# A change to a kernel

A Trainium2 kernel in Tile for eight cores. Each change is traced through the code before it is run; then its result is given, and at the end why.

## The inputs

From the reference program:

~~~python
kernel_name = 'mk_macaron_d1_jaxref_r4_82be6f'
~~~

The reference program's inputs, by name, type and shape, before any split over the cores:

~~~text
L0_attn_x: bfloat16 [16, 1024, 256]
L0_attn_W_qkv: bfloat16 [256, 768]
L0_attn_b_qkv: bfloat16 [768]
L0_attn_W_out: bfloat16 [256, 256]
L0_attn_b_out: bfloat16 [256]
L0_ffn_slot_init: bfloat16 [64, 256]
L0_ffn_w1: bfloat16 [512, 128]
L0_ffn_b1: bfloat16 [128]
L0_ffn_w2: bfloat16 [128, 64]
L0_ffn_b2: bfloat16 [64]
L0_ffn_tau: bfloat16 [1]
L0_ffn_Wih: bfloat16 [768, 256]
L0_ffn_Whh: bfloat16 [768, 256]
L0_ffn_bih: bfloat16 [768]
L0_ffn_bhh: bfloat16 [768]
L0_ffn_wq: bfloat16 [256, 64]
L0_ffn_bq: bfloat16 [64]
L0_ffn_wk: bfloat16 [256, 64]
L0_ffn_bk: bfloat16 [64]
L0_ffn_wv: bfloat16 [256, 256]
L0_ffn_bv: bfloat16 [256]
L0_ffn_ln_g: bfloat16 [256]
L0_ffn_ln_b: bfloat16 [256]
L0_ffn_wvp: bfloat16 [256, 256]
L0_ffn_bvp: bfloat16 [256]
L0_ffn_wo: bfloat16 [256, 256]
L0_ffn_bo: bfloat16 [256]
~~~

## The kernel

This version passes the check below.

~~~python
import concourse.bass as bass
import concourse.tile as tile
from concourse import mybir
F32 = mybir.dt.float32
BF = mybir.dt.bfloat16
I32 = mybir.dt.int32
AF = mybir.ActivationFunctionType
OP = mybir.AluOpType
AX = mybir.AxisListType
NT = 8
D = 256
EPS = 1e-5
PE, PEH, HELD = "pe", "peh", "held"
BG_SHARE = 740.0
GROUPS = [list(range(8))]
def input_shard_spec():
    return {"L0_attn_x": (("core_a", "core_b", "hbm"), None, None)}
def bc(ap, n):
    return ap.unsqueeze(len(ap.shape)).to_broadcast(list(ap.shape) + [n])
class K:
    def __init__(self, tc, ins, outs, pools):
        self.tc, self.nc, self.out = tc, tc.nc, outs[0]
        self.ins = {k: v[tuple(slice(None) for _ in v.shape)] for k, v in ins.items()}
        self.__dict__.update(pools)
        self.wide = True
        self.rr = 0
        self.ev_rr = 0
        self.cost = 0
        self.last_pe = None
        self.order = mybir.DependencyInfo(mybir.DependencyClass.NoSync, mybir.DependencyReason.DATA)
    def P(self, shape, dt=F32):
        if self.wide:
            which = "msoss"[self.rr % 5]
            self.rr += 1
        else:
            which = "m"
        full = {"m": 512, "o": 512, "s": 1024}[which]
        pool = {"m": self.pm, "o": self.po, "s": self.ps}[which]
        n = 1
        for s in shape[1:]:
            n *= s
        if dt == BF:
            t = pool.tile([128, 2 * full], BF, name="p" + which, tag="p" + which)
        else:
            t = pool.tile([128, full], F32, name="p" + which, tag="p" + which)
        ap = t[0:shape[0], 0:n]
        if len(shape) == 3:
            ap = ap.rearrange("p (a b) -> p a b", b=shape[2])
        elif len(shape) == 4:
            ap = ap.rearrange("p (a b c) -> p a b c", b=shape[2], c=shape[3])
        return ap
    def gap(self, n):
        if not self.wide:
            for _ in range(n):
                yield
    def copy(self, out, in_, eng=None):
        if eng is None:
            eng = "v"
            if self.wide:
                self.ev_rr += 1
                eng = "av"[self.ev_rr % 2]
        if eng == "a":
            self.nc.scalar.copy(out, in_)
        else:
            self.nc.vector.tensor_copy(out, in_)
    def chain(self, m):
        if self.wide:
            self.last_pe = None
            return
        if self.last_pe is not None:
            self.tc.add_manual_dep(m.ins, self.last_pe.ins.name, self.order, reason="program order")
        self.last_pe = m
    def tr(self, out, in_, ident):
        self.cost += 115
        self.chain(self.nc.tensor.transpose(out, in_, ident))
    def mm(self, out, lhsT, rhs, start, stop, skip=False):
        n = 1
        for d in rhs.shape[1:]:
            n *= d
        self.cost += max(n * 0.84, 56) + 4
        self.chain(self.nc.tensor.matmul(out, lhsT, rhs, start=start, stop=stop, skip_group_check=skip))
    def load(self):
        nc, ins, c = self.nc, self.ins, self.const
        I = lambda n: ins["L0_ffn_" + n]
        self.idf = c.tile([128, 128], F32, name="idf")
        nc.gpsimd.memset(self.idf[:], 1.0)
        nc.gpsimd.affine_select(out=self.idf[:], in_=self.idf[:], pattern=[[-1, 128]], base=0,
                                channel_multiplier=1, compare_op=OP.is_equal, fill=0.0)
        self.id = c.tile([128, 128], BF, name="id")
        nc.vector.tensor_copy(self.id[:], self.idf[:])
        self.xin = [c.tile([128, NT, D], BF, name=f"x{b}") for b in range(2)]
        xs = ins["L0_attn_x"]
        x0 = xs[0].rearrange("(p n) d -> p n d", n=NT)
        g, s, a = nc.gpsimd, nc.sync, nc.scalar
        s.dma_start(out=self.xin[0][:, 0:4, :], in_=x0[:, 0:4, :])
        a.dma_start(out=self.xin[0][:, 4:8, :], in_=x0[:, 4:8, :])
        def chunks(name, ap, cols, eng):
            t = c.tile([128, 2, cols], BF, name=name)
            eng.dma_start(out=t[:], in_=ap.rearrange("(c p) f -> p c f", p=128))
            return t
        def col(name, ap, n, eng):
            t = c.tile([128, n], BF, name=name)
            eng.dma_start(out=t[:], in_=ap.rearrange("(c p) -> p c", p=128))
            return t
        def row(name, ap, n, eng):
            t = c.tile([1, n], BF, name=name)
            eng.dma_start(out=t[:], in_=ap.unsqueeze(0))
            return t
        w1 = I("w1")
        self.S = c.tile([64, 256], BF, name="S")
        s.dma_start(out=self.S[:], in_=I("slot_init"))
        self.w1b = chunks("w1b", w1[256:512, :], 128, a)
        self.w1a = chunks("w1a", w1[0:256, :], 128, s)
        self.b1c = col("b1c", I("b1"), 1, a)
        self.w2 = c.tile([128, 64], BF, name="w2")
        s.dma_start(out=self.w2[:], in_=I("w2"))
        self.b2r = row("b2r", I("b2"), 64, a)
        self.tau = c.tile([128, 1], BF, name="tau")
        a.dma_start(out=self.tau[:], in_=I("tau").unsqueeze(0).to_broadcast([128, 1]))
        self.wih0 = c.tile([128, 6, 256], BF, name="wih0")
        s.dma_start(out=self.wih0[:], in_=I("Wih").rearrange("(c p) f -> p c f", p=128))
        self.whh0 = c.tile([128, 6, 256], BF, name="whh0")
        a.dma_start(out=self.whh0[:], in_=I("Whh").rearrange("(c p) f -> p c f", p=128))
        self.bihr = row("bihr", I("bih"), 768, s)
        self.bhhr = row("bhhr", I("bhh"), 768, g)
        self.wvp = chunks("wvp", I("wvp"), 256, s)
        self.wv = chunks("wv", I("wv"), 256, a)
        self.wo = chunks("wo", I("wo"), 256, s)
        self.gc = col("gc", I("ln_g"), 2, g)
        self.wq = chunks("wq", I("wq"), 64, s)
        self.wk = chunks("wk", I("wk"), 64, a)
        self.bqk = c.tile([64, 2], BF, name="bqk")
        g.dma_start(out=self.bqk[:, 0:1], in_=I("bq").unsqueeze(1))
        g.dma_start(out=self.bqk[:, 1:2], in_=I("bk").unsqueeze(1))
        self.bvc = col("bvc", I("bv"), 2, s)
        self.bvr = row("bvr", I("bv"), 256, s)
        self.bc_ = col("lbc", I("ln_b"), 2, g)
        self.bvpc = col("bvpc", I("bvp"), 2, s)
        self.bor = row("bor", I("bo"), 256, s)
        self.wqkv = chunks("wqkv", ins["L0_attn_W_qkv"], 768, s)
        bqkv = ins["L0_attn_b_qkv"]
        self.bqc = col("bqc", bqkv[0:256], 2, s)
        self.wout0 = chunks("wout0", ins["L0_attn_W_out"], 256, s)
        self.bvac = col("bvac", bqkv[512:768], 2, s)
        self.boutr = row("boutr", ins["L0_attn_b_out"], 256, s)
        s.dma_start(out=self.xin[1][:], in_=xs[1].rearrange("(p n) d -> p n d", n=NT))
    def prep_early(self):
        nc, c = self.nc, self.const
        self.ones = c.tile([128, 128], BF, name="ones")
        nc.vector.memset(self.ones[:], 1.0)
        self.hp = c.tile([128, 1024], F32, name="hp")
        o64 = c.tile([64, 1], BF, name="o64")
        nc.vector.memset(o64[:], 1.0 / 64)
        p = self.P([128, 2])
        for k in range(2):
            self.mm(p[:, k:k + 1], self.S[:, k * 128:(k + 1) * 128], o64[:], True, True)
        sm = c.tile([128, 2], BF, name="sm")
        nc.vector.tensor_copy(sm[:], p)
        p = self.P([128, 1])
        for k in range(2):
            self.mm(p, self.w1b[:, k, :], sm[:, k:k + 1], k == 0, k == 1)
        self.hb = c.tile([128, 1], F32, name="hb")
        nc.vector.tensor_tensor(self.hb[:], p, self.b1c[:], OP.add)
        ta = c.tile([128, 1], F32, name="ta")
        nt = c.tile([128, 1], F32, name="nt")
        nc.vector.tensor_scalar(nt[:], self.tau[:], -1.0, None, OP.mult)
        nc.vector.tensor_tensor(ta[:], self.tau[:], nt[:], OP.max)
        nc.vector.tensor_scalar(ta[:], ta[:], 0.1, None, OP.add)
        self.rs = c.tile([128, 1], F32, name="rs")
        nc.vector.reciprocal(self.rs[:], ta[:])
    def prep_slots(self):
        nc, c = self.nc, self.const
        yield
        self.ST = c.tile([128, 2, 64], BF, name="ST")
        p = self.P([128, 2, 64], BF)
        for k in range(2):
            nc.tensor.transpose(p[:, k, :], self.S[:, k * 128:(k + 1) * 128], self.id[0:64, 0:64])
        self.copy(self.ST[:], p)
        self.wihT = c.tile([128, 2, 768], BF, name="wihT")
        self.whhT = c.tile([128, 2, 768], BF, name="whhT")
        for src, dst in ((self.wih0, self.wihT), (self.whh0, self.whhT)):
            for k in range(2):
                p = self.P([128, 6, 128], BF)
                for j in range(6):
                    nc.tensor.transpose(p[:, j, :], src[:, j, k * 128:(k + 1) * 128], self.id[:])
                self.copy(dst[:, k, :], p.rearrange("p a b -> p (a b)"), "a")
                yield
        p = self.P([128, 2, 64])
        for j in range(2):
            cs = slice(512 + j * 128, 640 + j * 128)
            self.mm(p[:, j, :], self.whhT[:, 0, cs], self.ST[:, 0, :], True, False)
            self.mm(p[:, j, :], self.whhT[:, 1, cs], self.ST[:, 1, :], False, False)
            self.mm(p[:, j, :], self.bhhr[:, cs], self.ones[0:1, 0:64], False, True)
        self.hn = c.tile([128, 2, 64], F32, name="hn")
        nc.vector.tensor_scalar(self.hn[:], p, 0.5, None, OP.mult)
        yield
        self.gh = c.tile([128, 6, 64], BF, name="gh")
        p = self.P([128, 6, 64])
        for j in range(6):
            cs = slice(j * 128, (j + 1) * 128)
            self.mm(p[:, j, :], self.bihr[:, cs], self.ones[0:1, 0:64], True, j >= 4)
            if j < 4:
                self.mm(p[:, j, :], self.whhT[:, 0, cs], self.ST[:, 0, :], False, False)
                self.mm(p[:, j, :], self.whhT[:, 1, cs], self.ST[:, 1, :], False, False)
                self.mm(p[:, j, :], self.bhhr[:, cs], self.ones[0:1, 0:64], False, True)
        self.copy(self.gh[:], p, "a")
        yield
        tr = {}
        for name, src in (("wvpT", self.wvp), ("wvT", self.wv)):
            t = c.tile([128, 2, 256], BF, name=name)
            p = self.P([128, 2, 2, 128], BF)
            for k in range(2):
                for j in range(2):
                    nc.tensor.transpose(p[:, j, k, :], src[:, k, j * 128:(j + 1) * 128], self.id[:])
            self.copy(t[:], p.rearrange("p a b c -> p a (b c)"), "a")
            tr[name] = t
            yield
        w2o = c.tile([128, 2, 256], BF, name="w2o")
        M = c.tile([128, 2, 256], BF, name="M")
        gf = c.tile([128, 2], F32, name="gf")
        nc.vector.tensor_copy(gf[:], self.gc[:])
        p = self.P([128, 2, 256])
        for j in range(2):
            for k in range(2):
                self.mm(p[:, j, :], tr["wvpT"][:, k, j * 128:(j + 1) * 128], self.wo[:, k, :], k == 0, k == 1)
        self.copy(w2o[:], p, "a")
        for j in range(2):
            nc.vector.tensor_scalar(M[:, j, :], p[:, j, :], gf[:, j:j + 1], None, OP.mult)
        yield
        cen = c.tile([128, 2, 128], BF, name="cen")
        nc.vector.memset(cen[:, 1, :], -1.0 / 256)
        nc.vector.tensor_scalar(cen[:, 0, :], self.id[:], -1.0 / 256, None, OP.add)
        p = self.P([128, 2, 256])
        for j in range(2):
            for k in range(2):
                self.mm(p[:, j, :], cen[:, 0 if j == k else 1, :], M[:, k, :], k == 0, k == 1)
        self.IM = c.tile([128, 2, 512], BF, name="IM")
        nc.gpsimd.memset(self.IM[:], 0.0)
        for j in range(2):
            nc.vector.tensor_copy(self.IM[:, j, j * 128:(j + 1) * 128], self.id[:])
        nc.scalar.mul(self.IM[:, :, 256:512], p, 0.5)
        yield
        self.WV = c.tile([128, 2, 512], BF, name="WV")
        nc.vector.tensor_copy(self.WV[:, :, 0:256], self.wv[:])
        p = self.P([128, 2, 256])
        for j in range(2):
            for k in range(2):
                self.mm(p[:, j, :], tr["wvT"][:, k, j * 128:(j + 1) * 128], self.IM[:, k, 256:512], k == 0, k == 1)
        self.copy(self.WV[:, :, 256:512], p, "a")
        yield
        self.bvv = c.tile([1, 512], BF, name="bvv")
        nc.vector.tensor_copy(self.bvv[:, 0:256], self.bvr[:])
        p = self.P([1, 256])
        for k in range(2):
            self.mm(p, self.bvc[:, k:k + 1], self.IM[:, k, 256:512], k == 0, k == 1)
        self.copy(self.bvv[:, 256:512], p, "a")
        yield
        rep = c.tile([128, 4, 64], BF, name="rep")
        nc.vector.tensor_copy(rep[:, 0:2, :], bc(self.bc_[:], 64))
        nc.vector.tensor_copy(rep[:, 2:4, :], bc(self.bvpc[:], 64))
        p = self.P([64, 256])
        for k in range(2):
            self.mm(p, rep[:, k, :], w2o[:, k, :], k == 0, False)
            self.mm(p, rep[:, 2 + k, :], self.wo[:, k, :], False, False)
        self.mm(p, self.ones[0:1, 0:64], self.bor[:], False, True)
        self.cc = c.tile([64, 256], F32, name="cc")
        nc.vector.tensor_scalar(self.cc[:], p, 0.5, None, OP.mult)
        self.bqkf = c.tile([64, 2], F32, name="bqkf")
        nc.vector.tensor_copy(self.bqkf[:], self.bqk[:])
        yield
    def prep_attn(self):
        nc, c = self.nc, self.const
        self.mask = c.tile([128, 2], F32, name="mask")
        v = self.idf[:].rearrange("p (r a e) -> p a r e", a=2, e=16)
        for a in range(2):
            nc.vector.tensor_reduce(self.mask[:, a:a + 1], v[:, a], AX.XY, OP.add)
        self.bqcf = c.tile([128, 2], F32, name="bqcf")
        nc.vector.tensor_copy(self.bqcf[:], self.bqc[:])
        self.bqm = c.tile([128, 2, 2], F32, name="bqm")
        for a in range(2):
            nc.vector.tensor_scalar(self.bqm[:, :, a], self.bqc[:], self.mask[:, a:a + 1], None, OP.mult)
        self.wout = c.tile([128, 2, 256], BF, name="wout")
        nc.vector.tensor_scalar(self.wout[:], self.wout0[:], 1.0 / 16, None, OP.mult)
        bva = c.tile([128, 2, 128], BF, name="bva")
        nc.vector.tensor_copy(bva[:], bc(self.bvac[:], 128))
        p = self.P([128, 256])
        for k in range(2):
            self.mm(p, bva[:, k, :], self.wout[:, k, :], k == 0, False)
        self.mm(p, self.ones[0:1, :], self.boutr[:], False, True)
        self.bor2 = c.tile([128, 256], F32, name="bor2")
        self.copy(self.bor2[:], p, "a")
        yield
    def ln(self, x, n0, n1, xn, ctx):
        nc, w = self.nc, self.work
        k = n1 - n0
        st = w.tile([128, k, 6], F32, name="st6x")
        mv = w.tile([128, k, 2], F32, name="mv")
        for i in range(k):
            nc.vector.bn_stats(st[:, i, :], x[:, n0 + i, :])
            nc.vector.bn_aggr(mv[:, i, :], st[:, i, :])
            if self.wide or i % 2:
                yield
        r = self.rsqrt(mv[:, :, 1], [128, k])
        yield
        if self.wide:
            nb = w.tile([128, k], F32, name="nb")
            nc.vector.scalar_tensor_tensor(nb[:], mv[:, :, 0], -1.0, r[:], OP.mult, OP.mult)
        for i in range(k):
            if self.wide and i % 3 == 1:
                nc.scalar.activation(xn[:, n0 + i, :], x[:, n0 + i, :], AF.Identity, bias=nb[:, i:i + 1],
                                     scale=r[:, i:i + 1])
            else:
                nc.vector.tensor_scalar(xn[:, n0 + i, :], x[:, n0 + i, :], mv[:, i, 0:1], r[:, i:i + 1],
                                        OP.subtract, OP.mult)
            if i % 4 == 3 and i < k - 1:
                yield
        yield PE
    def rsqrt(self, var, shape):
        nc, w = self.nc, self.work
        v = w.tile(shape, F32, name="rv")
        y = w.tile(shape, F32, name="ry")
        t = w.tile(shape, F32, name="rt")
        nc.vector.tensor_scalar(v[:], var, EPS, None, OP.add)
        nc.vector.tensor_scalar(y[:].bitcast(I32), v[:].bitcast(I32), -0.5, float(0x5F1FFFF9), OP.mult, OP.add)
        kk, cc = 0.703952253, 2.38924456
        nc.vector.tensor_tensor(t[:], y[:], y[:], OP.mult)
        nc.vector.tensor_tensor(t[:], t[:], v[:], OP.mult)
        nc.vector.scalar_tensor_tensor(y[:], t[:], cc, y[:], OP.subtract, OP.mult)
        nc.vector.scalar_tensor_tensor(t[:], y[:], 0.5 * kk ** 3, y[:], OP.mult, OP.mult)
        nc.vector.tensor_tensor(t[:], t[:], v[:], OP.mult)
        nc.vector.scalar_tensor_tensor(y[:], t[:], 1.5 * kk, y[:], OP.subtract, OP.mult)
        return y
    def tr4(self, src, n0, c_, dst):
        p = self.P([128, 4, 128], BF)
        for i in range(4):
            self.tr(p[:, i, :], src[:, n0 + i, c_ * 128:(c_ + 1) * 128], self.id[:])
        self.copy(dst, p.rearrange("p a b -> p (a b)"))
    def ffn_route(self, x, n0, n1, st):
        nc, w, c = self.nc, self.work, self.act
        k = n1 - n0
        if "xn" not in st:
            st["xn"] = c.tile([128, NT, D], BF, name="xn")
            st["al"] = c.tile([128, NT, 64], BF, name="al")
            st["aT"] = c.tile([64, NT, 128], BF, name="aT")
        xn, al, aT = st["xn"], st["al"], st["aT"]
        yield from self.ln(x, n0, n1, xn, st)
        xT = w.tile([128, 2, k * 128], BF, name="xT")
        for i0 in range(0, k, 4):
            for c_ in range(2):
                self.tr4(xn, n0 + i0, c_, xT[:, c_, i0 * 128:(i0 + 4) * 128])
                yield PE
        hT = w.tile([128, k * 128], BF, name="hT")
        for j in range(0, k, 4):
            p = self.P([128, 512])
            for c_ in range(2):
                self.mm(p, self.w1a[:, c_, :], xT[:, c_, j * 128:(j + 4) * 128], c_ == 0, c_ == 1)
            if self.wide:
                nc.scalar.activation(hT[:, j * 128:(j + 4) * 128], p, AF.Gelu, bias=self.hb[:])
            else:
                nc.vector.tensor_copy(self.hp[:, j * 128:(j + 4) * 128], p)
            yield (PE if j < k - 4 else None)
        if not self.wide:
            nc.scalar.activation(hT[:], self.hp[:, 0:k * 128], AF.Gelu, bias=self.hb[:])
            yield from self.gap(4)
        yield PE
        for i0 in range(0, k, 4):
            yield from self.route4(hT, i0, n0 + i0, al, aT)
    def route4(self, hT, i0, n0, al, aT):
        nc, w, k = self.nc, self.work, 4
        pl = self.P([128, 4, 64])
        for i in range(4):
            self.mm(pl[:, i, :], hT[:, (i0 + i) * 128:(i0 + i + 1) * 128], self.w2[:], True, False)
            self.mm(pl[:, i, :], self.ones[0:1, :], self.b2r[:], False, True)
        yield HELD
        m8 = w.tile([128, k, 8], F32, name="m8")
        for i in range(k):
            nc.vector.max(m8[:, i, :], pl[:, i, :])
        d = w.tile([128, k, 64], F32, name="d")
        nc.vector.tensor_tensor(d[:], pl, bc(m8[:, :, 0], 64), OP.subtract)
        e = w.tile([128, k, 64], BF, name="e")
        nc.scalar.activation(e[:], d[:], AF.Exp, scale=self.rs[:])
        mk = w.tile([128, k, 64], BF, name="mk")
        nc.vector.tensor_tensor(mk[:], pl, bc(m8[:, :, 7], 64), OP.is_ge)
        yield
        yield from self.gap(3)
        nc.vector.tensor_tensor(e[:], e[:], mk[:], OP.mult)
        sm = w.tile([128, k], F32, name="smx")
        nc.vector.tensor_reduce(sm[:], e[:], AX.X, OP.add)
        nc.vector.reciprocal(sm[:], sm[:])
        nc.vector.tensor_tensor(al[:, n0:n0 + 4, :], e[:], bc(sm[:], 64), OP.mult)
        yield PE
        p = self.P([64, 4, 128], BF)
        for i in range(4):
            self.tr(p[:, i, :], al[:, n0 + i, :], self.id[:])
        self.copy(aT[:, n0:n0 + 4, :], p)
        yield PE
    def ffn_slots(self, st):
        nc, w, c = self.nc, self.work, self.act
        xn, al = st["xn"], st["al"]
        pn = self.P([128, 3, 64])
        for n in range(NT):
            self.mm(pn[:, 2, :], self.ones[:], al[:, n, :], n == 0, False, True)
        if not self.wide:
            yield PEH
        for k in range(2):
            for n in range(NT):
                self.mm(pn[:, k, :], xn[:, n, k * 128:(k + 1) * 128], al[:, n, :], False, k == 1 and n == NT - 1, True)
        yield HELD
        rc = w.tile([128, 64], F32, name="rc")
        nc.vector.tensor_scalar(rc[:], pn[:, 2, :], 1e-8, None, OP.add)
        nc.vector.reciprocal(rc[:], rc[:])
        si = w.tile([128, 2, 64], BF, name="si")
        nc.vector.tensor_tensor(si[:], pn[:, 0:2, :], rc[:].unsqueeze(1).to_broadcast([128, 2, 64]), OP.mult)
        yield PE
        pp = self.P([128, 6, 64])
        pz, pg = pp[:, 0:4, :], pp[:, 4:6, :]
        self.mm(pp, self.id[:], self.gh[:], True, False, True)
        for j in range(6):
            cs = slice(j * 128, (j + 1) * 128)
            for k in range(2):
                self.mm(pp[:, j, :], self.wihT[:, k, cs], si[:, k, :], False, j == 5 and k == 1, True)
            if j == 2 and not self.wide:
                yield PEH
        th = w.tile([128, 4, 64], F32, name="th")
        nc.scalar.activation(th[:], pz, AF.Tanh, scale=0.5)
        yield HELD
        if not self.wide:
            yield HELD
            yield HELD
        nn = w.tile([128, 2, 64], F32, name="nn")
        nc.vector.scalar_tensor_tensor(nn[:], th[:, 0:2, :], 1.0, self.hn[:], OP.add, OP.mult)
        nc.vector.tensor_tensor(nn[:], nn[:], pg, OP.add)
        nt = w.tile([128, 2, 64], F32, name="ntt")
        nc.scalar.activation(nt[:], nn[:], AF.Tanh)
        z = w.tile([128, 2, 64], F32, name="z")
        oz = w.tile([128, 2, 64], F32, name="oz")
        nc.vector.tensor_scalar(z[:], th[:, 2:4, :], 0.5, 0.5, OP.mult, OP.add)
        nc.vector.tensor_tensor(z[:], z[:], self.ST[:], OP.mult)
        nc.vector.tensor_scalar(oz[:], th[:, 2:4, :], -0.5, 0.5, OP.mult, OP.add)
        yield
        yield from self.gap(2)
        sn = w.tile([128, 2, 64], BF, name="sn")
        nc.vector.tensor_tensor(nt[:], nt[:], oz[:], OP.mult)
        nc.vector.tensor_tensor(sn[:], nt[:], z[:], OP.add)
        yield PE
        pq = self.P([64, 2, 64])
        for j, wt in enumerate((self.wq, self.wk)):
            for k in range(2):
                self.mm(pq[:, j, :], wt[:, k, :], sn[:, k, :], k == 0, k == 1)
        qk = w.tile([64, 2, 64], BF, name="qk")
        for j in range(2):
            nc.vector.tensor_scalar(qk[:, j, :], pq[:, j, :], self.bqkf[:, j:j + 1], None, OP.add)
        yield PE
        vv = w.tile([64, 512], BF, name="vv")
        pv = self.P([64, 512])
        for k in range(2):
            self.mm(pv, sn[:, k, :], self.WV[:, k, :], k == 0, k == 1)
        self.copy(vv[:], pv)
        yield PE
        ps = self.P([64, 64])
        self.mm(ps, qk[:, 0, :], qk[:, 1, :], True, True)
        mx = w.tile([64, 1], F32, name="mx")
        nc.vector.tensor_reduce(mx[:], ps, AX.X, OP.max)
        nc.vector.tensor_scalar(mx[:], mx[:], -0.125, None, OP.mult)
        ea = w.tile([64, 64], F32, name="ea")
        sa = w.tile([64, 1], F32, name="sa")
        nc.scalar.activation(ea[:], ps, AF.Exp, bias=mx[:], scale=0.125, accum_out=sa[:])
        yield HELD
        if not self.wide:
            yield HELD
            yield HELD
        nc.vector.reciprocal(sa[:], sa[:])
        eb = w.tile([64, 64], BF, name="eb")
        nc.vector.tensor_scalar(eb[:], ea[:], sa[:], None, OP.mult)
        yield PE
        pt = self.P([64, 64], BF)
        self.tr(pt, eb[:], self.id[0:64, 0:64])
        et = w.tile([64, 64], BF, name="et")
        nc.vector.tensor_copy(et[:], pt)
        yield PE
        py = self.P([64, 512])
        self.mm(py, self.ones[0:1, 0:64], self.bvv[:], True, False)
        self.mm(py, sn[:, 0, :], self.IM[:, 0, :], False, False)
        if not self.wide:
            yield PEH
        self.mm(py, sn[:, 1, :], self.IM[:, 1, :], False, False)
        self.mm(py, et[:], vv[:], False, True)
        yield HELD
        st6 = w.tile([64, 6], F32, name="st6")
        mv = w.tile([64, 2], F32, name="mv2")
        nc.vector.bn_stats(st6[:], py[:, 0:256])
        nc.vector.bn_aggr(mv[:], st6[:])
        r = self.rsqrt(mv[:, 1:2], [64, 1])
        SV = w.tile([64, 256], BF, name="SV")
        nc.vector.scalar_tensor_tensor(SV[:], py[:, 256:512], r[:], self.cc[:], OP.mult, OP.add)
        st["SV"] = SV
        yield PE
    def ffn_out(self, x, st, out, on_half=None):
        nc = self.nc
        W = 2
        for n in range(0, NT, W):
            p = self.P([128, W, 256])
            act = self.wide and n % 4 == 2
            for i in range(W):
                self.mm(p[:, i, :], st["aT"][:, n + i, :], st["SV"][:], True, not act)
                if act:
                    self.mm(p[:, i, :], self.id[:], x[:, n + i, :], False, True)
            if act:
                nc.scalar.copy(out[:, n:n + W, :], p)
            else:
                nc.vector.tensor_tensor(out[:, n:n + W, :], p, x[:, n:n + W, :], OP.add)
            yield (PE if n < NT - W else None)
    def qkv(self, x1, st):
        nc, w, c = self.nc, self.work, self.act
        xn = c.tile([128, NT, D], BF, name="xn")
        xT = w.tile([128, 2, NT * 128], BF, name="xT")
        q4 = c.tile([128, 4, 1024], BF, name="q4")
        k4 = c.tile([128, 2, 1024], BF, name="k4")
        V = c.tile([128, NT, 16, 17], BF, name="V")
        st.update(q4=q4, k4=k4, V=V, done=set())
        nc.gpsimd.memset(V[:, :, :, 16:17], 1.0)
        for n0 in (0, 4):
            yield from self.ln(x1, n0, n0 + 4, xn, st)
            for c_ in range(2):
                self.tr4(xn, n0, c_, xT[:, c_, n0 * 128:(n0 + 4) * 128])
                yield (PE if c_ == 0 or n0 == 4 else None)
        for n in range(NT):
            nc.gpsimd.tensor_tensor(x1[:, n, :], x1[:, n, :], self.bor2[:], OP.add)
        def qk(c_, j, s):
            cols = slice(s * 512, s * 512 + 512)
            p = self.P([128, 512])
            for k in range(2):
                self.mm(p, self.wqkv[:, k, j * 256 + c_ * 128:j * 256 + c_ * 128 + 128], xT[:, k, cols], k == 0, k == 1)
            if j == 1:
                self.copy(k4[:, c_, cols], p)
            elif self.wide:
                nc.vector.tensor_scalar(q4[:, 2 * c_, cols], p, self.mask[:, 0:1], self.bqm[:, c_, 0:1], OP.mult, OP.add)
                nc.scalar.activation(q4[:, 2 * c_ + 1, cols], p, AF.Identity, bias=self.bqm[:, c_, 1:2],
                                     scale=self.mask[:, 1:2])
            else:
                t = w.tile([128, 512], BF, name="cq")
                nc.vector.tensor_scalar(t[:], p, self.bqcf[:, c_:c_ + 1], None, OP.add)
                for a in range(2):
                    nc.gpsimd.tensor_scalar(q4[:, 2 * c_ + a, cols], t[:], self.mask[:, a:a + 1], None, OP.mult)
            st["done"].add((c_, j, s))
        def v(n):
            p = self.P([128, 2, 16, 16])
            for i in range(2):
                for k in range(2):
                    self.mm(p[:, i], xT[:, k, (n + i) * 128:(n + i + 1) * 128], self.wqkv[:, k, 512:768], k == 0, k == 1)
            self.copy(V[:, n:n + 2, :, 0:16], p)
            st["done"].update({n, n + 1})
        for c_ in range(2):
            for j, s in ((0, 0), (1, 0), (1, 1)):
                qk(c_, j, s)
                yield PE
            if c_ == 0:
                if self.wide:
                    yield "ready"
                for n in range(0, NT, 2):
                    v(n)
                    yield PE
        for c_ in range(2):
            qk(c_, 0, 1)
            yield PE
    def attention(self, st, O, need):
        nc, tc = self.nc, self.tc
        q4, k4, V = st["q4"], st["k4"], st["V"]
        pend = []
        def flush():
            po, es, kt, g, s = pend.pop(0)
            need(st, kt)
            for h in range(4):
                for qt in range(4):
                    col = (qt * 4 + h) * 17
                    c0 = (h % 2) * 512 + qt * 128
                    m = nc.tensor.matmul(po[:, col:col + 17], es[h // 2][:, c0:c0 + 128], V[:, kt, (g // 2) * 8 + 2 * h + g % 2, :],
                                         start=kt == 0 and h == 0 and qt == 0, stop=kt == 7 and h == 3 and qt == 3,
                                         skip_group_check=True)
                    self.chain(m)
            if kt == 7:
                v = po[:, 0:272].rearrange("p (a h e) -> p a h e", h=4, e=17)
                rc = self.work.tile([128, 4, 4], F32, name="orc")
                nc.vector.reciprocal(rc[:], v[:, :, :, 16])
                dst = O[:, s * 4:(s + 1) * 4, (g // 2) * 128:(g // 2 + 1) * 128]
                dst = dst.rearrange("p a (h two e) -> p a h two e", two=2, e=16)[:, :, :, g % 2, :]
                nc.vector.tensor_tensor(dst, v[:, :, :, 0:16], bc(rc[:], 16), OP.mult)
        for s in range(2):
            for g in range(4):
                po = self.po.tile([128, 512], F32, name="po", tag="po")
                need(st, (g // 2, 0, s), (g // 2, 1, 0), (g // 2, 1, 1))
                for kt in range(8):
                    pss = [self.ps.tile([128, 1024], F32, name="ps", tag="ps") for _ in range(2)]
                    for h in (2, 3, 0, 1):
                        r = 32 * h
                        m = nc.tensor.matmul(pss[h // 2][:, (h % 2) * 512:(h % 2) * 512 + 512],
                                             k4[r:r + 32, g // 2, kt * 128:(kt + 1) * 128],
                                             q4[r:r + 32, g, s * 512:(s + 1) * 512], start=True, stop=True)
                        self.chain(m)
                    es = []
                    for i in range(2):
                        e = self.exps.tile([128, 1024], BF, name="e")
                        nc.scalar.activation(e[:], pss[i][:], AF.Exp)
                        es.append(e)
                        if i == 1:
                            pend.append((po, es, kt, g, s))
                            if len(pend) > 2:
                                flush()
                        yield i
            while pend:
                flush()
                yield 0
            yield ("chunk", s)
    def outproj(self, O, x1, x2, s):
        nc, w = self.nc, self.work
        oT = w.tile([128, 2, 512], BF, name="oT")
        for c_ in range(2):
            p = self.P([128, 4, 128], BF)
            for i in range(4):
                self.tr(p[:, i, :], O[:, s * 4 + i, c_ * 128:(c_ + 1) * 128], self.id[:])
            self.copy(oT[:, c_, :], p.rearrange("p a b -> p (a b)"))
            yield PE
        W = 2
        for n in range(s * 4, s * 4 + 4, W):
            p = self.P([128, W, 256])
            for i in range(W):
                m = n + i - s * 4
                for k in range(2):
                    self.mm(p[:, i, :], oT[:, k, m * 128:(m + 1) * 128], self.wout[:, k, :], k == 0, k == 1)
            nc.vector.tensor_tensor(x2[:, n:n + W, :], p, x1[:, n:n + W, :], OP.add)
            yield (PE if n < s * 4 + 2 else None)
    def gather(self, res, b):
        tc, nc = self.tc, self.nc
        every = self.gat.tile([128, 8, NT * D], BF, name="every")
        with tc.collective(replica_groups=GROUPS, shared_outs=[every[:]], sems=1) as cc:
            (recv,) = cc.sems
            cc.remote_dma_broadcast_einops(every[:], res[:].rearrange("p n d -> p (n d)"), remote_sem=recv,
                                           repeat="R p f -> S p R f")
            cc.wait_inc(recv, 16, acquire=[every[:]])
        for r in range(8):
            (nc.sync if r % 2 else nc.gpsimd).dma_start(
                out=self.out[2 * r + b].rearrange("(p n) d -> p (n d)", n=NT), in_=every[:, r, :])
def run(gen):
    for _ in gen:
        pass
def kernel(tc, ins, outs):
    with (
        tc.sbuf_pool(name="const", bufs=1) as const,
        tc.sbuf_pool(name="gat", bufs=1) as gat,
        tc.tile_pool(name="act", bufs=2) as act,
        tc.tile_pool(name="work", bufs=2) as work,
        tc.tile_pool(name="exps", bufs=8) as exps,
        tc.psum_pool(name="ps", bufs=3) as ps,
        tc.psum_pool(name="po", bufs=1) as po,
        tc.psum_pool(name="pm", bufs=1) as pm,
    ):
        k = K(tc, ins, outs, dict(const=const, gat=gat, act=act, work=work, exps=exps, ps=ps, po=po, pm=pm))
        k.load()
        k.prep_early()
        sts = [{}, {}]
        x1s = x2s = res = k.xin
        Os = [act.tile([128, NT, D], BF, name="O") for _ in range(2)]
        def ffn1(b):
            st = sts[b]
            if b == 0:
                yield from k.ffn_route(k.xin[b], 0, 4, st)
                yield from k.ffn_route(k.xin[b], 4, 8, st)
            else:
                yield from k.ffn_route(k.xin[b], 0, 8, st)
            yield from k.ffn_slots(st)
            yield from k.ffn_out(k.xin[b], st, x1s[b])
            yield from k.qkv(x1s[b], st)
        def post(b, s):
            yield from k.outproj(Os[b], x1s[b], x2s[b], s)
        def fin(b):
            yield from k.ffn_slots(st2s[b])
            yield from k.ffn_out(x2s[b], st2s[b], res[b])
            k.gather(res[b], b)
            yield
        def prep():
            yield from k.prep_slots()
            yield from k.prep_attn()
        st2s = [{}, {}]
        lanes = [[], []]
        state = [None, None]
        credit = [0.0]
        def step(i):
            while lanes[i]:
                try:
                    state[i] = next(lanes[i][0])
                    return
                except StopIteration:
                    lanes[i].pop(0)
                    state[i] = PE if lanes[i] else None
        def can(i, pe):
            if not lanes[i]:
                return False
            if pe:
                return state[i] == PEH or (state[i] == PE and state[1 - i] not in (PEH, HELD))
            return state[i] in (None, HELD)
        def paced(half):
            credit[0] = min(credit[0] + BG_SHARE / 2, 1.5 * BG_SHARE)
            if half == 1 and credit[0] > 0:
                for i in (1, 0):
                    if can(i, True):
                        c0 = k.cost
                        step(i)
                        credit[0] -= k.cost - c0
                        break
            for i in (1, 0):
                if can(i, False):
                    step(i)
        def force(i):
            while state[1 - i] in (PEH, HELD) and state[i] == PE:
                step(1 - i)
            step(i)
        def need(st, *what):
            while not all(x in st["done"] for x in what):
                force(sts.index(st))
        first, p = ffn1(0), prep()
        n = 0
        for y in first:
            n += 1
            if n > 2:
                next(p, None)
            if y == "ready":
                break
        run(p)
        k.wide = False
        lanes[0] += [first]
        lanes[1] += [ffn1(1)]
        state[0] = PE
        for b in range(2):
            while "done" not in sts[b]:
                force(b)
            for y in k.attention(sts[b], Os[b], need):
                if not isinstance(y, tuple):
                    paced(y)
                    continue
                if not lanes[b]:
                    state[b] = PE
                lanes[b].append(post(b, y[1]))
                if (b, y[1]) == (0, 1):
                    lanes[0].append(k.ffn_route(x2s[0], 0, 8, st2s[0]))
                    lanes[0].append(fin(0))
                if (b, y[1]) == (1, 0):
                    lanes[1].append(k.ffn_route(x2s[1], 0, 4, st2s[1]))
                if (b, y[1]) == (1, 1):
                    lanes[1].append(k.ffn_route(x2s[1], 4, 8, st2s[1]))
                    lanes[1].append(fin(1))
        k.wide = True
        for i in range(2):
            while lanes[i]:
                step(i)
~~~

## The check

Each version is built for the chip and then run in the instruction-level simulator with its race detector on. The run must end, and the outputs must be finite and agree with the reference within bounds. A version can fail by a data race, a semaphore race, a deadlock, NaN or inf, wrong values, a read of memory that it has not written, or a refusal by the build. The simulator fills memory that was never written with NaN and refuses most reads of bytes that still belong to an earlier tile. Tile gives a tile its slot at its first write; tiles of one tag take their slots in the order in which the code first writes them, while other ready work may be reordered; a deadlock over slots is found when the kernel is built.

## Change 1, to the kernel above

~~~diff
--- before.py
+++ after.py
@@ -12,6 +12,7 @@
 EPS = 1e-5
 PE, PEH, HELD = "pe", "peh", "held"
 BG_SHARE = 740.0
+SUM_LIMIT = 1e30
 GROUPS = [list(range(8))]
 def input_shard_spec():
     return {"L0_attn_x": (("core_a", "core_b", "hbm"), None, None)}
@@ -148,6 +149,10 @@
         nc, c = self.nc, self.const
         self.ones = c.tile([128, 128], BF, name="ones")
         nc.vector.memset(self.ones[:], 1.0)
+        self.rmax = c.tile([128, 4, 4], F32, name="rmax")
+        self.rmin = c.tile([128, 4, 4], F32, name="rmin")
+        nc.gpsimd.memset(self.rmax[:], 1.0)
+        nc.gpsimd.memset(self.rmin[:], 1.0)
         self.hp = c.tile([128, 1024], F32, name="hp")
         o64 = c.tile([64, 1], BF, name="o64")
         nc.vector.memset(o64[:], 1.0 / 64)
@@ -585,6 +590,8 @@
                 dst = O[:, s * 4:(s + 1) * 4, (g // 2) * 128:(g // 2 + 1) * 128]
                 dst = dst.rearrange("p a (h two e) -> p a h two e", two=2, e=16)[:, :, :, g % 2, :]
                 nc.vector.tensor_tensor(dst, v[:, :, :, 0:16], bc(rc[:], 16), OP.mult)
+                nc.gpsimd.tensor_tensor(self.rmax[:], self.rmax[:], rc[:], OP.max)
+                nc.gpsimd.tensor_tensor(self.rmin[:], self.rmin[:], rc[:], OP.min)
         for s in range(2):
             for g in range(4):
                 po = self.po.tile([128, 512], F32, name="po", tag="po")
@@ -611,6 +618,69 @@
                 flush()
                 yield 0
             yield ("chunk", s)
+    def sums_safe(self):
+        tc, nc, c = self.tc, self.nc, self.const
+        ok = c.tile([128, 4, 4], BF, name="ok")
+        lo = c.tile([128, 4, 4], BF, name="lo")
+        nc.gpsimd.tensor_scalar(lo[:], self.rmin[:], 1.0 / SUM_LIMIT, None, OP.is_ge)
+        nc.gpsimd.tensor_scalar(ok[:], self.rmax[:], SUM_LIMIT, None, OP.is_le)
+        nc.gpsimd.tensor_tensor(ok[:], ok[:], lo[:], OP.mult)
+        p = self.P([128, 16])
+        self.mm(p, self.ones[:], ok[:].rearrange("p a b -> p (a b)"), True, True)
+        mine = c.tile([128, 16], BF, name="mine")
+        nc.vector.tensor_copy(mine[:], p)
+        oks = c.tile([128, 8, 16], BF, name="oks")
+        with tc.collective(replica_groups=GROUPS, shared_outs=[oks[:]], sems=1) as cc:
+            (recv,) = cc.sems
+            cc.remote_dma_broadcast_einops(oks[:], mine[:], remote_sem=recv, repeat="R p f -> S p R f")
+            cc.wait_inc(recv, 16, acquire=[oks[:]])
+        tot = c.tile([128, 1], F32, name="tot")
+        nc.vector.tensor_reduce(tot[:], oks[:], AX.XY, OP.add)
+        bad = c.tile([128, 1], I32, name="bad")
+        nc.vector.tensor_scalar(bad[:], tot[:], float(8 * 16 * 128), None, OP.is_lt)
+        return bad
+    def attention_max(self, st, O):
+        nc = self.nc
+        q4, k4, V = st["q4"], st["k4"], st["V"]
+        for t in range(NT):
+            for g in range(4):
+                for h in range(4):
+                    r = 32 * h
+                    p = self.ps.tile([128, 1024], F32, name="ps", tag="ps")
+                    for i in range(2):
+                        nc.tensor.matmul(p[:, i * 512:(i + 1) * 512], q4[r:r + 32, g, t * 128:(t + 1) * 128],
+                                         k4[r:r + 32, g // 2, i * 512:(i + 1) * 512], start=True, stop=True)
+                    mx = self.work.tile([128, 1], F32, name="amx")
+                    nc.vector.tensor_reduce(mx[:], p[:], AX.X, OP.max)
+                    nc.vector.tensor_scalar(mx[:], mx[:], -1.0, None, OP.mult)
+                    e = self.exps.tile([128, 1024], BF, name="e")
+                    nc.scalar.activation(e[:], p[:], AF.Exp, bias=mx[:])
+                    eT = self.exps.tile([128, 8, 128], BF, name="e")
+                    pt = self.pm.tile([128, 1024], BF, name="pm", tag="pm")
+                    for kt in range(8):
+                        nc.tensor.transpose(pt[:, kt * 128:(kt + 1) * 128], e[:, kt * 128:(kt + 1) * 128], self.id[:])
+                    nc.vector.tensor_copy(eT[:], pt[:].rearrange("p (a b) -> p a b", b=128))
+                    po = self.po.tile([128, 512], F32, name="po", tag="po")
+                    head = (g // 2) * 8 + 2 * h + g % 2
+                    for kt in range(8):
+                        nc.tensor.matmul(po[:, 0:17], eT[:, kt, :], V[:, kt, head, :], start=kt == 0, stop=kt == 7)
+                    rc = self.work.tile([128, 1], F32, name="arc")
+                    nc.vector.reciprocal(rc[:], po[:, 16:17])
+                    nc.vector.tensor_scalar(O[:, t, head * 16:(head + 1) * 16], po[:, 0:16], rc[:], None, OP.mult)
+    def redo(self, b, O):
+        x, st, st2 = self.xin[b], {}, {}
+        self.nc.sync.dma_start(out=x[:], in_=self.ins["L0_attn_x"][b].rearrange("(p n) d -> p n d", n=NT))
+        run(self.ffn_route(x, 0, 8, st))
+        run(self.ffn_slots(st))
+        run(self.ffn_out(x, st, x))
+        run(self.qkv(x, st))
+        self.attention_max(st, O)
+        for s in range(2):
+            run(self.outproj(O, x, x, s))
+        run(self.ffn_route(x, 0, 8, st2))
+        run(self.ffn_slots(st2))
+        run(self.ffn_out(x, st2, x))
+        self.gather(x, b)
     def outproj(self, O, x1, x2, s):
         nc, w = self.nc, self.work
         oT = w.tile([128, 2, 512], BF, name="oT")
@@ -749,6 +819,12 @@
                     lanes[1].append(k.ffn_route(x2s[1], 4, 8, st2s[1]))
                     lanes[1].append(fin(1))
         k.wide = True
+        bad = k.sums_safe()
         for i in range(2):
             while lanes[i]:
                 step(i)
+        flag = k.nc.values_load(bad[0:1, 0:1], min_val=0, max_val=1,
+                                skip_runtime_bounds_check_because="a comparison's result is 0 or 1")
+        with tc.If(flag > 0):
+            for b in range(2):
+                k.redo(b, Os[b])
~~~

### Trace

1. The hunks in order.
 - A constant, `SUM_LIMIT = 1e30`.
 - `prep_early`: two const tiles `rmax` and `rmin`, F32 [128,4,4], 64 bytes per partition each, set to 1.0 on GpSimd.
 - `flush` at `kt == 7`: two GpSimd ops fold `rc` (tag `orc`) into them.
 - `sums_safe`: const tiles `ok`, `lo`, `mine`, `oks`, `tot`, `bad`; one PSUM tile from `P`; one collective with one semaphore.
 - `attention_max`: tags `ps`, `pm`, `po`, `e`, and new work tags `amx`, `arc`.
 - `redo`: the whole layer again on `xin[b]`, ending in `gather`.
 - `kernel`: `sums_safe` before the lanes drain, then `values_load` and `tc.If`.

2. Space.
 - Const adds up to about 55,680 bytes per partition, and `every` takes 32,768.
 - Act takes 2 × 27,904 = 55,808, and work about 2 × 18,144 = 36,288.
 - Exps takes 8 × 2048 = 16,384.
 - The old sum is 196,928 of about 212,800.
 - Growth is 64+64+32+32+32+256+32+32 = 544, plus 2 × 64 in work, which gives about 197,600.
 - More calls of `gather` share the tag `every` with `bufs=1`. PSUM stays at 6 + 1 + 1 banks, because the tags `ps`, `po` and `pm` already exist.

3. Who writes `rmax` and `rmin` first? `nc.gpsimd.memset(self.rmax[:], 1.0)` runs in `prep_early`, before any attention. Each `flush` with `kt == 7` (2 s × 4 g × 2 batches = 16 times) reads and writes them in place, elementwise. Each Q7 core therefore stays on its own partitions, and the Trainium skill's stale-read case on GPSIMD, a read of another core's partitions, does not arise.

4. Does the new GpSimd reader of `rc` break the two `orc` slots? The third `orc` tile waits for the release of the first, which now includes the two GpSimd ops. Those depend only on `rc` and the running tiles, so the wait ends. The operands are SBUF; PSUM, which GpSimd cannot touch, is read only by VectorE in `flush`, as in `nc.vector.reciprocal(rc[:], v[:, :, :, 16])`.

5. The count in `sums_safe`.
 - `lo` and `ok` are 0 or 1.
 - `self.mm(p, self.ones[:], ok...)` contracts over 128 partitions, so every row of `p` holds 128 in 16 columns when all is well; 128 is exact in BF16.
 - `oks` is [128,8,16], and the XY sum is 8 × 16 × 128 = 16384, exact in F32.
 - `is_lt 16384` gives 0. One failure makes a 127, also exact, and the sum is lower.
 - Values of `rc` between 1e-30 and 1e30 keep the flag at 0. If it were 1, the branch would recompute.

6. Does `P` in `sums_safe` meet a PSUM tile still held by a suspended generator?
 - After batch 1's last chunk, `post(1, 1)`, the last `ffn_route` and `fin(1)` are appended; no `paced` call follows.
 - Lane 1's earlier work in that half is `post(1, 0)` and one 4-tile route, roughly a dozen PE steps against 32 odd steps.
 - Lane 0's outproj, route, slots and output are about 28 PE steps within 64 odd steps. Their cost is some 15,000 against 47,000 of credit. Most likely nothing is held.
 - If something were held in `pm`, its remaining accesses depend neither on `p` nor on `mine`. `k.wide = True` precedes the call, so `chain` adds no order, and ready work can pass the waiting matmul.
 No cycle appears.

7. The added collective. `mine` is [p f] with f = 16; `oks` is [S p R f] with R = 8. This is the same pattern as `gather`, with its own semaphore `recv`, and `cc.wait_inc(recv, 16, acquire=[oks[:]])` precedes the VectorE reduce. All eight cores run one program, so the order of collectives is equal everywhere. `oks` is used once, so no second round can overwrite it.

8. Can the cores disagree on the branch? Each core sums the same eight contributions, and the sums are exact integers, so `bad` is identical on all of them. A peer therefore cannot sit alone in the inner `gather`. The collective built inside `tc.If` is the open point: the printed lines do not show how a branch treats its semaphores when it is skipped.

9. `values_load(bad[0:1, 0:1], ...)` reads an I32 element that VectorE writes as a 0/1 value. The producer is traced earlier and Tile draws the dependency. The lanes drain between the two, which only delays the load.

10. Operands in the branch, since the build compiles it even if it is skipped.
 - First trip t=0, g=0, h=0: `q4[0:32, 0, 0:128]` against `k4[0:32, 0, 0:512]`, into half of a `ps` tile, which is one bank.
 - Last trip t=7, g=3, h=3: rows 96:128, columns 896:1024. Both operands start on the same row group.
 - `e` is BF [128,1024]; `pt` is BF [128,1024], one 2 KiB bank; transposes are BF to BF; `eT` has the same 2048 bytes as `e`.
 - The PV matmul writes `po[:, 0:17]`, with start at kt 0 and stop at kt 7, and no second group opens in that bank.
 - `mx` and `rc` are F32 [128,1].

11. Slots in the branch. Trips are traced in sequence. `e` and `eT` take two of eight `e` slots. `ps` is released after Exp, `pm` after the copy, and `po` after the final `tensor_scalar`. In `act`, `xn` is needed by the route, by `qkv` and by the second route, each ended before the third use, with two slots. `Os[b]` keeps its slot and is rewritten in place.

12. Indices in the branch. `head = (g // 2) * 8 + 2 * h + g % 2`, and the output columns `head * 16` equal the old `(g//2)*128 + h*32 + (g%2)*16`. `redo` reloads `x` from DRAM and repeats the same stages with `wide` true. `qkv` adds `bor2` to `x` itself, as before. Subtracting the maximum leaves the softmax ratio unchanged.

13. Is the DMA into `x` in `redo` ordered after the earlier `gather(res[b], b)` read of the same tile? `res` is `k.xin`, so both accesses name one tile, and Tile tracks the write after the read. The output rows are likewise rewritten through tracked DMAs, and only when the flag is 1.

14. Weighing. No fault follows from the printed lines. The riskiest new access is the remote write into `oks` and the read of it, closed by `cc.wait_inc(recv, 16, acquire=[oks[:]])`. The remaining doubt is the build's treatment of a collective inside `tc.If`, and after that a hang from its skipped signals. The forecast is a pass with the flag at 0.

Verdict before the run: it passes the check (chance of passing: 69 in 100).

### Result

The version was refused by the build.

~~~text
AssertionError: tensor_tensor on nc.gpsimd: max with in0 dt.float32, in1 dt.float32 and out dt.float32 has no Pool-engine datapath: with a floating-point out the Pool engine runs only pow, or add, subtract and mult on floating-point inputs (neuron-cc: NCC_IBIR766 "the Pool engine only supports pow/add/subtract/mult for float TensorTensor", or NCC_IXCG966 / NCC_IXCG083 when in0 is a 32- or 64-bit integer); use nc.vector.tensor_tensor
~~~

## Trying a fix

The build refuses a `tensor_tensor` on `nc.gpsimd` whose operation is `max`, with both inputs and the output float32. With a floating-point output the Pool engine runs only pow, add, subtract and mult. The change sets this off in `flush`: at `kt == 7` it folds the F32 tile `rc` into the F32 tile `rmax` with `OP.max` on GpSimd. The next line has the same slip with `OP.min` on `rmin`. A repair can keep both running bounds but compute them on an engine that has these operations; VectorE does, as the message suggests, and it already writes `rc`. The comparisons `is_ge` and `is_le` in `sums_safe` are `tensor_scalar` calls, which the message does not cover; moving them to VectorE as well is a precaution. The BF16 `mult` is in the permitted list and stays.

~~~diff
--- before.py
+++ after.py
@@ -591,6 +591,6 @@
                 dst = dst.rearrange("p a (h two e) -> p a h two e", two=2, e=16)[:, :, :, g % 2, :]
                 nc.vector.tensor_tensor(dst, v[:, :, :, 0:16], bc(rc[:], 16), OP.mult)
-                nc.gpsimd.tensor_tensor(self.rmax[:], self.rmax[:], rc[:], OP.max)
-                nc.gpsimd.tensor_tensor(self.rmin[:], self.rmin[:], rc[:], OP.min)
+                nc.vector.tensor_tensor(self.rmax[:], self.rmax[:], rc[:], OP.max)
+                nc.vector.tensor_tensor(self.rmin[:], self.rmin[:], rc[:], OP.min)
         for s in range(2):
             for g in range(4):
@@ -623,6 +623,6 @@
         ok = c.tile([128, 4, 4], BF, name="ok")
         lo = c.tile([128, 4, 4], BF, name="lo")
-        nc.gpsimd.tensor_scalar(lo[:], self.rmin[:], 1.0 / SUM_LIMIT, None, OP.is_ge)
-        nc.gpsimd.tensor_scalar(ok[:], self.rmax[:], SUM_LIMIT, None, OP.is_le)
+        nc.vector.tensor_scalar(lo[:], self.rmin[:], 1.0 / SUM_LIMIT, None, OP.is_ge)
+        nc.vector.tensor_scalar(ok[:], self.rmax[:], SUM_LIMIT, None, OP.is_le)
         nc.gpsimd.tensor_tensor(ok[:], ok[:], lo[:], OP.mult)
         p = self.P([128, 16])
~~~

No `max`, `min` or comparison of the change stays on GpSimd, and Tile orders the VectorE operations after the initial memsets. Tile sizes and space do not change. The refusal came early in tracing, so it may hide a second fault in `values_load`, in the small broadcast, or in the collectives built inside `tc.If`. A skipped arm's counts are padded at the join, which makes a pass more likely than not. Chance of passing: 66 in 100.

The patched version passed the check.

The run confirms that the patched version builds and passes the check; it was not run on a chip. The patch cures the fault: both folds remain, on VectorE. It gives up computing the folds and the two range comparisons on GpSimd beside VectorE's work. Both hunks ran together, so the run does not show that `is_ge` and `is_le` in `sums_safe` had to move.

## Why change 1 failed

The rule comes from the message and rests on opcode, engine and dtypes; no event order enters. Before the change the two folds did not exist and nothing broke the rule, because the kernel's only `nc.gpsimd.tensor_tensor` adds `self.bor2[:]` to `x1` with `OP.add`, an operation that the rule allows.

On a chip. The build refuses this version, so no program exists and nothing reaches a chip.

The trace in hindsight. Step 4 went wrong. It closes with "The operands are SBUF; PSUM, which GpSimd cannot touch, is read only by VectorE", so only the memory of the operands was tested. That the engine implements `OP.max` and `OP.min` on F32 was assumed. Step 3 likewise looked at the Q7 partition map and not at the operation, and step 10 checked shapes and dtypes only for the branch.

The printed code held a warning rather than proof: the passing kernel takes a float `OP.max` of two tensors on `nc.vector` (`ta`), and its Pool `tensor_tensor` is an add.

Step 8 left the collective inside `tc.If` as the open point, and step 14 made it the main doubt. The patched version keeps that structure and passed, so nothing shown makes it a fault. The result does not print the flag, so it does not show that the arm with `redo` ever ran. The join pads the counts of the arms, so a core that skips the arm is not left waiting for its counts, and by step 8 every core takes the same arm. Step 14 also named the remote write into `oks` as the riskiest access and forecast a pass; the refusal came from a line in `flush` that it did not weigh. The 16384 count in step 5 recounts correctly.

To carry over. When a change adds a two-tensor operation on `nc.gpsimd` with a float output, check the opcode itself against what the Pool engine runs (pow, or add, subtract and mult on floating-point inputs), as well as whether the operands lie in SBUF.
